# A change to a kernel

A Trainium2 kernel in raw Bass. Each change is traced through the code before it is run; then its result is given, and at the end why.

## The inputs

From the reference program:

~~~python
kernel_name = 'mk_seq_postln_d1_jaxref_r8_88af9b'
_drawn_inputs = setup_inputs
def setup_inputs(seed: int=0):
    np.random.seed(seed)
    _w = jnp.asarray
    def _L0_attn_setup():
        import jax, jax.numpy as jnp
        import numpy as np
        N_HEADS = 16
        MODEL_DIM = 128
        INPUT_DIM = 128
        HEAD_DIM = MODEL_DIM // N_HEADS
        key = jax.random.key(seed)
        k_x, k_wq, k_bq, k_wo, k_bo = jax.random.split(key, 5)
        B, S = (2, 256)
        x = jax.random.normal(k_x, (B, S, INPUT_DIM), dtype=jnp.float32)
        lim1 = 1.0 / np.sqrt(INPUT_DIM)
        w_qkv = jax.random.uniform(k_wq, (INPUT_DIM, 3 * MODEL_DIM), minval=-lim1, maxval=lim1, dtype=jnp.float32)
        b_qkv = jax.random.uniform(k_bq, (3 * MODEL_DIM,), minval=-lim1, maxval=lim1, dtype=jnp.float32)
        lim2 = 1.0 / np.sqrt(MODEL_DIM)
        w_out = jax.random.uniform(k_wo, (MODEL_DIM, MODEL_DIM), minval=-lim2, maxval=lim2, dtype=jnp.float32)
        b_out = jax.random.uniform(k_bo, (MODEL_DIM,), minval=-lim2, maxval=lim2, dtype=jnp.float32)
        return {'x': x, 'w_qkv': w_qkv, 'b_qkv': b_qkv, 'w_out': w_out, 'b_out': b_out}
    _L0_attn_in = _L0_attn_setup()
    def _L0_ffn_setup():
        import jax, jax.numpy as jnp
        import numpy as np
        D_MODEL, FF_DIM = (128, 256)
        N_SHARED, N_ROUTED, TOP_K = (1, 8, 2)
        BATCH, SEQ = (2, 256)
        key = jax.random.key(seed)
        ks = jax.random.split(key, 8)
        init = lambda k, shape: jax.random.normal(k, shape, jnp.float32) * 0.02
        x = jax.random.normal(ks[0], (BATCH, SEQ, D_MODEL), jnp.float32)
        Wg = init(ks[1], (D_MODEL, N_ROUTED))
        Ws1 = init(ks[2], (D_MODEL, FF_DIM))
        Ws3 = init(ks[3], (D_MODEL, FF_DIM))
        Ws2 = init(ks[4], (FF_DIM, D_MODEL))
        We1 = init(ks[5], (N_ROUTED, D_MODEL, FF_DIM))
        We3 = init(ks[6], (N_ROUTED, D_MODEL, FF_DIM))
        We2 = init(ks[7], (N_ROUTED, FF_DIM, D_MODEL))
        return {'x': x, 'Wg': Wg, 'Ws1': Ws1, 'Ws3': Ws3, 'Ws2': Ws2, 'We1': We1, 'We3': We3, 'We2': We2}
    _L0_ffn_in = _L0_ffn_setup()
    _d = {'L0_attn_x': _L0_attn_in['x'], 'L0_attn_w_qkv': _L0_attn_in['w_qkv'], 'L0_attn_b_qkv': _L0_attn_in['b_qkv'], 'L0_attn_w_out': _L0_attn_in['w_out'], 'L0_attn_b_out': _L0_attn_in['b_out'], 'L0_ffn_Wg': _L0_ffn_in['Wg'], 'L0_ffn_Ws1': _L0_ffn_in['Ws1'], 'L0_ffn_Ws3': _L0_ffn_in['Ws3'], 'L0_ffn_Ws2': _L0_ffn_in['Ws2'], 'L0_ffn_We1': _L0_ffn_in['We1'], 'L0_ffn_We3': _L0_ffn_in['We3'], 'L0_ffn_We2': _L0_ffn_in['We2']}
    _x0 = _d['L0_attn_x']
    _d['L0_attn_x'] = jax.random.normal(jax.random.fold_in(jax.random.key(seed), 1), (8, 512, 128), dtype=_x0.dtype)
    del _x0
    return _d
def setup_inputs(seed=0):
    import zlib
    import numpy as np
    out = dict(_drawn_inputs(seed))
    spreads = {}
    factors = {'L0_attn_w_qkv': 3.569,
     'L0_attn_b_qkv': 6.055,
     'L0_attn_w_out': 3.353,
     'L0_ffn_Wg': 8.0,
     'L0_ffn_Ws1': 8.0,
     'L0_ffn_Ws3': 8.0,
     'L0_ffn_Ws2': 8.0,
     'L0_ffn_We1': 8.0,
     'L0_ffn_We3': 8.0,
     'L0_ffn_We2': 8.0}
    for name, (base, spread) in spreads.items():
        noise = np.random.default_rng([zlib.crc32(name.encode()), seed]).standard_normal(out[name].shape)
        drawn = base * np.exp(spread * noise) if base else spread * noise
        out[name] = jnp.asarray(drawn.astype(out[name].dtype))
    for name, factor in factors.items():
        out[name] = (out[name] * factor).astype(out[name].dtype)
    return out
~~~

## The kernel

This version passes the check below. Parts that the changes do not touch are left out, as marked.

~~~python
from collections import namedtuple
from contextlib import ExitStack
import concourse.bass as bass
from concourse import mybir
F32 = mybir.dt.float32
F32R = mybir.dt.float32r
BF16 = mybir.dt.bfloat16
I32 = mybir.dt.int32
ALU = mybir.AluOpType
ACT = mybir.ActivationFunctionType
AX = mybir.AxisListType
P = 128
EPS = 1e-5
TOP_K = 2
class Jobs:
    def __init__(self, batches):
        self.quads = 4 * batches
        self.batches = batches
        self.index = {}
        n = 0
        for s in range(-4, self.quads + 4):
            for at in range(8):
                for kind in self.at(s // 4, s % 4, at):
                    self.index[kind, s] = n
                    n += 1
        self.total = n
        self.period = self.index["mT", 12] - self.index["mT", 8]
# ... lines 28 to 50 left out
    def number(self, kind, b, i):
        if isinstance(b, int):
            return self.index[kind, 4 * b + i]
        return b * self.period + (self.index[kind, 8 + i] - 2 * self.period)
def layer(nc, x, w_qkv, b_qkv, w_out, b_out, wg, ws1, ws3, ws2, we1, we3, we2, out):
    B, S, D = x.shape
    E, _, F = we1.shape
    NC = 16
    HD = D // NC
    NCH = S // P
    QUADS = B * S // P
    TILES = QUADS
    SCALE = 1.0 / float(HD) ** 0.5
    KR = 9 * HD
    PR = 3 * HD
    K_ROWS = [(0, 0, 3), (PR, 1, 3), (PR + 2 * HD, 0, 1), (2 * PR, 2, 3), (2 * PR + HD, 0, 2)]
    STACK_DMAS = 3 + len(K_ROWS)
    KM = KR + 2
    NE = E + 1
    SLOTS = TILES * TOP_K + E
    ROW = D + 2
    NFC = F // P
    NBUF = 8
    assert SLOTS % NBUF == 0 and SLOTS % 8 == 0
    jobs = Jobs(B)
    SETUP_STEPS = 4
    CLEARS = 7
    ALONE = (mybir.EngineType.Pool, mybir.EngineType.SP)
    ctx = ExitStack()
    with ctx:
        def sb(name, shape, dt=F32):
            return ctx.enter_context(nc.sbuf_tensor(name, shape, dt))
        def psum(name, shape):
            return ctx.enter_context(nc.psum_tensor(name, shape, F32))
        def sem(name):
            return ctx.enter_context(nc.semaphore(name))
        parts_dram = nc.dram_tensor("parts_dram", (2, 2, 4, 3, P, 32), BF16).ap()
        x1_dram = nc.dram_tensor("x1_dram", (TILES * P, D), F32).ap()
        slots_dram = nc.dram_tensor("slots_dram", (SLOTS * P, ROW), F32).ap()
        y2_dram = nc.dram_tensor("y2_dram", (1 + TILES * P * TOP_K, D), F32).ap()
# ... lines 91 to 129 left out
        half = sb("half", [P, NCH])
# ... lines 131 to 144 left out
        before = sb("before", [P, NCH, E])
        count = sb("count", [P, E, NCH])
# ... lines 147 to 158 left out
        slot = sb("slot", [P, TOP_K, NCH])
# ... lines 160 to 211 left out
        CLEARED = 16 * (SLOTS // 8)
        CONSTS = 11
        high_done = sem("high_done")
        low_done = sem("low_done")
        SPLITS = [(QUADS - 2, at) for at in (1, 3, 5, 7)] + [(QUADS - 1, at) for at in (1, 3, 5, 6, 7)]
        ROUTE_STEPS = 44
        CHOSEN = 14
        PLACED = 38
        def need(eng, s, value):
            if isinstance(value, int) and value <= 0:
                return
            eng.wait_ge(s, value)
            if not isinstance(value, int) and eng.engine in ALONE:
                eng.sem_inc(passed, 1)
        def has(b, i, ahead):
            return not isinstance(b, int) or 0 <= 4 * b + i + ahead < QUADS
        def finishing(b):
            return not isinstance(b, int) or 1 <= b <= B
        def routing(b):
            return not isinstance(b, int) or 2 <= b <= B
        def run_stages(eng, stage):
            for s in range(-4, 8):
                stage(s // 4, s % 4)
            with eng.Fori(2, B - 1) as b:
                for i in range(4):
                    stage(b, i)
            for s in range(QUADS - 4, QUADS + 1):
                stage(s // 4, s % 4)
        def choose(dve, b, at):
            def done(n):
                dve.wait_ge(route_step, ROUTE_STEPS * b + n)
            def per_tile(ap):
                return ap[:, :, None].broadcast_to([P, NCH, E])
# ... lines 245 to 281 left out
            else:
# ... lines 283 to 287 left out
                dve.scalar_tensor_tensor(rows[:, :, :, D + 1].rearrange("p t j -> p j t"), top[:],
                                         1.0 / (1 + TOP_K), tot[:, None, :].broadcast_to([P, TOP_K, NCH]),
                                         ALU.mult, ALU.mult).then_inc(route_step, 1)
        def read_counts(dve, b, bank, read):
            dve.wait_ge(route_step, ROUTE_STEPS * b + 17)
            dve.tensor_copy(before[:], bank[:, 0:NCH * E].rearrange("p (t e) -> p t e", e=E)) \
               .then_inc(route_step, 1)
            dve.wait_ge(route_step, ROUTE_STEPS * b + 18)
            dve.tensor_copy(count[:], bank[:, NCH * E:2 * NCH * E].rearrange("p (t e) -> p e t", e=E)) \
               .then_inc(read, 1)
        def read_counts_job(dve, b):
            n = jobs.number("counts", b, 1)
            dve.wait_ge(job_ready, n + 1)
            read_counts(dve, b - 2, shared, job_read)
            dve.wait_ge(job_read, n + 1)
        def place(dve, b, at):
            def done(n):
                dve.wait_ge(route_step, ROUTE_STEPS * b + n)
            def per_expert(ap):
                return ap[:, :, None].broadcast_to([P, E, NCH])
            def by_tile(ap):
                return ap[:, None, :].broadcast_to([P, NCH, E])
            if at == 0:
# ... lines 311 to 314 left out
                dve.tensor_tensor(fits[:], per_expert(room[:]), limits[:, None, :].broadcast_to([P, E, NCH]),
                                  ALU.add).then_inc(route_step, 1)
                done(19)
                dve.tensor_tensor(held2[:], held[:], cum[:, :, NCH - 1], ALU.add).then_inc(route_step, 1)
                done(21)
                dve.tensor_tensor(fits[:], per_expert(held2[:]), fits[:], ALU.is_gt).then_inc(route_step, 1)
                done(22)
                dve.tensor_reduce(more[:], fits[:], AX.X, ALU.add).then_inc(route_step, 1)
                dve.tensor_tensor(cum[:], cum[:], count[:], ALU.subtract).then_inc(route_step, 1)
            elif at == 1:
                done(23)
                dve.tensor_tensor_scan(ends[:], ones[:, 0:E], more[:], 0.0, ALU.mult, ALU.add) \
                   .then_inc(route_step, 1)
                done(24)
                dve.tensor_tensor(cum[:], cum[:], per_expert(held[:]), ALU.add).then_inc(route_step, 1)
                done(25)
                dve.tensor_scalar(ends[:], ends[:], end[:, 0:1], None, ALU.add).then_inc(route_step, 1)
                done(26)
                dve.tensor_tensor(pos[:], before[:], cum[:].rearrange("p e t -> p t e"), ALU.add) \
                   .then_inc(route_step, 1)
            elif at == 2:
# ... lines 336 to 342 left out
                done(30)
                dve.tensor_tensor(pos[:], pos[:], by_tile(shift[:]), ALU.add).then_inc(route_step, 1)
                done(31)
                dve.tensor_tensor(shift2[:], shift2[:], shift[:], ALU.subtract).then_inc(route_step, 1)
            elif at == 3:
                done(33)
                dve.tensor_tensor(tmp[:], tmp[:], by_tile(shift2[:]), ALU.mult).then_inc(route_step, 1)
                done(34)
                dve.tensor_tensor(pos[:], pos[:], tmp[:], ALU.add).then_inc(route_step, 1)
                done(35)
                dve.tensor_tensor(sel[:], hot[:], pos[:, None].broadcast_to([P, TOP_K, NCH, E]), ALU.mult) \
                   .then_inc(route_step, 1)
                done(36)
                dve.tensor_reduce(slot[:], sel[:], AX.X, ALU.add).then_inc(route_step, 1)
                done(37)
                dve.tensor_copy(slot_i[:], slot[:]).then_inc(route_step, 1)
            else:
                dve.scalar_tensor_tensor(shift2[:], more[:], 0.0, shift2[:], ALU.is_gt, ALU.mult) \
                   .then_inc(route_step, 1)
                done(39)
                dve.tensor_tensor(shift[:], shift[:], shift2[:], ALU.add).then_inc(route_step, 1)
                dve.scalar_tensor_tensor(room[:], more[:], float(P), room[:], ALU.mult, ALU.add) \
                   .then_inc(route_step, 1)
                dve.tensor_copy(held[:], held2[:]).then_inc(route_step, 1)
                dve.tensor_copy(end[:], ends[:, E - 1:E]).then_inc(route_step, 1)
                dve.tensor_copy(all_ends[:, bass.ds(b, 1), :], ends[:, None, :]).then_inc(route_step, 1)
                done(ROUTE_STEPS)
        def copy_rows(pool, b):
            need(pool, x1_done, b + 1)
            need(pool, scattered, CLEARED + 16 * NCH * TOP_K * b)
            for j in range(TOP_K):
                pool.tensor_copy(rows[:, :, j, 0:D], x1[:]).then_inc(rows_done, 1)
            need(pool, ids_done, b)
            pool.tensor_copy(rows[:, :, :, D].bitcast(I32), ids_i[:]).then_inc(rows_done, 1)
            need(pool, rows_done, 3 * (b + 1))
            pool.tensor_scalar(ids_i[:], ids_i[:], NCH * P * TOP_K, None, ALU.add).then_inc(ids_done, 1)
        def scatter_rows(pool, b, copies):
            need(pool, route_step, ROUTE_STEPS * b + PLACED)
            for n in copies:
                t, j = divmod(n, TOP_K)
                pool.indirect_dma_start(slots_dram, bass.IndirectOffsetOnAxis(ap=slot_i[:, j, t:t + 1], axis=0),
                                        rows[:, t, j, :], None).then_inc(scattered, 16)
        def count_rows(pe, bank):
            both_flat = both[:].rearrange("p t e -> p (t e)")
            pe.matmul(bank[:, 0:NCH * E], lower[:], both_flat, start=True, stop=True)
            return pe.matmul(bank[:, NCH * E:2 * NCH * E], ones[:], both_flat, start=True, stop=True)
# ... lines 389 to 436 left out
        def act_job(act, kind, b, i):
# ... lines 438 to 441 left out
            elif kind == "qkv":
# ... lines 443 to 449 left out
                if has(b, i, 1):
                    need(act, v_ready, q + 1)
                    last = act.activation(v_raw[:].rearrange("p h c d -> p (h c d)"), shared[:, 2 * P:3 * P],
                                          ACT.Copy)
                last.then_inc(job_read, 1)
            elif kind == "oT":
                act.activation(valsT[:], shared[:], ACT.Copy).then_inc(job_read, 1)
# ... lines 457 to 462 left out
        def dve_job(dve, kind, b, i):
# ... lines 464 to 476 left out
            elif kind == "mT":
                need(dve, m_loaded, 32 * (q + 1))
                dve.tensor_scalar(m2[:, 0, :], shared[0:16, 0:P], -1.0, None, ALU.mult).then_inc(msplit_step, 1)
                need(dve, msplit_step, q + 2)
                dve.scalar_tensor_tensor(m2[:, 1, :], shared[0:16, 0:P], -1.0, m2[:, 0, :], ALU.mult,
# ... lines 482 to 487 left out
        def statistics(dve, b, at):
            if at == 1:
                dve.wait_ge(job_read, jobs.number("proj", b, 2) + 1)
            if at in (1, 3):
                for c in range(at - 1, at + 1):
                    dve.bn_stats(stats[:, c, :], res[:, c, :]).then_inc(stats_done, 1)
            if at == 5:
                dve.wait_ge(stats_done, NCH * b)
                dve.sem_inc(passed, 1)
                for c in range(NCH):
                    dve.bn_aggr(mv[:, c, :], stats[:, c, :]).then_inc(mv_done, 1)
        def normalize(dve, b, at):
            if at == 1:
                dve.wait_ge(rstd_done, b)
                need(dve, x1_stored, 64 * (b - 1))
                need(dve, rows_done, 3 * (b - 1))
            if at in (1, 3):
                for c in range(at - 1, at + 1):
                    ins = dve.tensor_scalar(x1[:, c, :], res[:, c, :], mv[:, c, 0:1], rstd[:, c:c + 1],
                                            ALU.subtract, ALU.mult)
                if at == 3:
                    ins.then_inc(x1_done, 1)
        def deviation(pool, b):
            need(pool, mv_done, NCH * b)
            pool.tensor_scalar(veps[:], mv[:, :, 1], EPS, None, ALU.add).then_inc(veps_done, 1)
            need(pool, veps_done, b)
            pool.tensor_tensor(rstd[:], veps[:], half[:], ALU.pow).then_inc(rstd_done, 1)
        def store_x1(sp, b):
            need(sp, x1_done, b)
            for low in range(4):
                sp.dma_start(x1_perm[b - 1, low], x1[32 * low:32 * low + 32]).then_inc(x1_stored, 16)
# ... lines 519 to 522 left out
        out_rows = out.rearrange("b (p c) d -> b p (c d)", p=P)
        def repeated(ap, n):
            return bass.AP(tensor=ap.tensor, offset=ap.offset, ap=[[0, n]] + [list(d) for d in ap.ap])
        xsum = prob[:, 0].rearrange("p h c t -> p (h c t)")[:, 0:TILES * D].rearrange("p (b c d) -> p b c d", b=B, d=D)
        x1_loaded = [sem(f"x1_loaded{n}") for n in range(B)]
        def load_x1(sp, n):
            sp.dma_start(xsum[:, n].rearrange("p c d -> p (c d)"), x1_rows[n]).then_inc(x1_loaded[n], 16)
# ... lines 530 to 534 left out
        def turn_x(pe, b):
            pe.wait_ge(x1_loaded[b], 16)
            need(pe, xT_low_done, b)
            for c in range(NCH):
                ins = pe.transpose(xT_bank[:, c * P:(c + 1) * P], xsum[:, b, c, :], ident[:])
            ins.then_inc(xT_ready, 1)
        def x_high(act, b):
            act.wait_ge(xT_ready, b + 1)
            need(act, hT_ready, 4 * (b - 1))
            act.activation(ebT_high[:, b % 2, :], xT_bank, ACT.Copy).then_inc(xT_high_done, 1)
        def x_low(dve, b):
            dve.wait_ge(xT_high_done, b + 1)
            dve.tensor_tensor(ebT_low[:, b % 2, :], xT_bank, ebT_high[:, b % 2, :].bitcast(F32), ALU.subtract) \
               .then_inc(xT_low_done, 1)
        def attention_sync(sp):
            sp.dma_start(w_raw[:], w_qkv.rearrange("i (c k d) -> i c k d", k=3, d=HD)).then_inc(qkv_loaded, 16)
            def load_x(b, i):
                if has(b, i, 2):
                    bb, ii = (b, i - 2) if i > 1 else (b - 1, i + 2)
                    need(sp, job_ready, jobs.number("xT", bb, ii) + 1)
                sp.dma_start(xin[:, i % 2, :], x_rows[bass.ds((4 * b + i + 4) * P, P), :]).then_inc(x_loaded[i % 2], 16)
            load_x(-1, 0)
            load_x(-1, 1)
# ... lines 558 to 567 left out
            def load_expert_weights(n):
                if n < 2:
                    w, at = (we1, we3)[n], w13[:, 0:E, n, :]
                    sp.dma_start(at, w.rearrange("e d f -> d e f")).then_inc(experts_loaded, 16)
                elif n < 2 + NFC:
                    c = n - 2
                    sp.dma_start(w2[:, 0:E, c, :], we2[:, c * P:(c + 1) * P, :].rearrange("e f d -> f e d")) \
                      .then_inc(experts_loaded, 16)
                elif n == 2 + NFC:
                    sp.dma_start(w13[:, E, 0, :], ws1).then_inc(experts_loaded, 16)
                    sp.dma_start(w13[:, E, 1, :], ws3).then_inc(experts_loaded, 16)
                    sp.dma_start(w2[:, E], ws2.rearrange("(c f) d -> f c d", f=P)).then_inc(experts_loaded, 16)
# ... lines 580 to 623 left out
        def attention_gpsimd(pool):
# ... lines 625 to 631 left out
            SCATTERED_AT = {(2, 1): range(3), (3, 0): range(3, 5), (3, 1): range(5, 8)}
            def scattering(b):
                return routing(b) and not (isinstance(b, int) and b == B)
            def columns_of_blanks():
                pool.wait_ge(cleared, CLEARS)
                pool.memset(v[:, :, :, :, HD:HD + 1], 1.0).then_inc(blank_done, 1)
                pool.memset(blank[:, D:D + 1].bitcast(I32), 2 * TOP_K * TILES * P).then_inc(blank_done, 1)
            def clear_slots(n):
                pool.wait_ge(blank_done, 2)
                pool.dma_start(slots_dram[n * 8 * P:(n + 1) * 8 * P, :].rearrange("(p r) d -> p r d", p=P),
                               blank[:, None, :].broadcast_to([P, 8, ROW])).then_inc(scattered, 16)
            def stage(b, i):
                q = 4 * b + i
# ... lines 645 to 665 left out
                if has(b, i, 1):
# ... lines 667 to 669 left out
                    pool.tensor_tensor(v[:, (i + 1) % 2, :, :, 0:HD], v_raw[:],
                                       bv[:, None].broadcast_to([P, 4, NCH, HD]), ALU.add).then_inc(v_ready, 1)
                if routing(b) and i == 0:
                    copy_rows(pool, b - 2)
# ... lines 674 to 685 left out
            def routing_constants():
# ... lines 687 to 689 left out
                for low in range(4):
                    pool.wait_ge(const_done, 3 + low)
                    pool.iota(ids_i[32 * low:32 * low + 32], pattern=[[TOP_K * 4, NCH], [1, TOP_K]],
                              base=1 + TOP_K * low, channel_multiplier=TOP_K * NC).then_inc(const_done, 1)
                pool.wait_ge(const_done, 7)
                pool.affine_select(out=lower[:], in_=ones[:], compare_op=ALU.is_gt, fill=0.0, base=0,
                                   pattern=[[1, P]], channel_multiplier=-1).then_inc(const_done, 1)
                pool.tensor_copy(iota_e[:], iota_i[:]).then_inc(const_done, 1)
                pool.tensor_scalar(limits[:], iota_i[:, 0:NCH], float(P), None, ALU.mult).then_inc(const_done, 1)
                pool.memset(after_tile0[:, :, 0:1], 0.0).then_inc(const_done, 1)
            run_stages(pool, stage)
# ... lines 701 to 728 left out
        def attention_vector(dve):
            def split_weights(e):
                dve.wait_ge(experts_loaded, 16 * 7)
                dve.tensor_copy(w13_high[:, e], w13[:, e]).then_inc(high_done, 1)
                dve.wait_ge(high_done, e + 1)
                dve.tensor_tensor(w13_low[:, e], w13[:, e], w13_high[:, e].bitcast(F32), ALU.subtract) \
                   .then_inc(low_done, 1)
# ... lines 736 to 767 left out
            dve.memset(ks[64:96, 1], 1.0).then_inc(ones_set, 1)
            dve.memset(half[:], -0.5).then_inc(cleared, 1)
            for state in (held, room, shift, end):
                dve.memset(state[:], 0.0).then_inc(cleared, 1)
# ... lines 772 to 782 left out
                def score_a(at, c):
                    if has(b, i, 2):
                        st, j, qc = (i + 2) % 4, at // 2, at % 2 * 2 + c
                        if c == 0:
                            need(pe, max_done, 8 * (q + 2) + at - 1)
                        ins = pe.matmul(scoreA[:, at % 2, c], qs[0:KR, st, j, qc * P:(qc + 1) * P],
                                        ks[0:KR, st, j, :], start=True, stop=True)
                        if c == 1:
                            ins.then_inc(a_ready, 1)
                def score_b(at, c):
                    if has(b, i, 0):
                        j, kc = at // 2, at % 2 * 2 + c
                        if at == 0 and c == 0:
                            pe.wait_ge(m_loaded, 32 * (q + 1))
                        need(pe, exp_done, 16 * q + 2 * at + c - 1)
                        pe.matmul(scoreB[:, c], ks[0:KM, i, j, kc * P:(kc + 1) * P], qs[0:KM, i, j, :],
                                  start=True, stop=True).then_inc(b_ready, 1)
# ... lines 800 to 848 left out
        fmv = lb([4, 2])
        fve = lb([4])
        fneg = lb([4])
        frs = lb([4])
        fmr = lb([4])
        owner = lb([1])
        late_owner = shared[0:1, 0:P]
        BESIDE = {0: ("counts", "valsT"), 1: ("oT",), 2: ("proj",), 7: ("x1T",), 8: ("gate",)}
        COUNT_AT, OWNER_AT = 16, 24
        STAGE_OF = {"counts": 1, "valsT": 1, "oT": 1, "proj": 2, "x1T": 3, "gate": 3}
        early = prob[:, 0].rearrange("p h c t -> p (h c t)")
        yb = early[:, TILES * D:TILES * D + 2 * 4 * TOP_K * D].rearrange("p (b c j d) -> p b c j d", b=2, c=4, j=TOP_K)
        z = early[:, TILES * D + 2 * 4 * TOP_K * D:][:, 0:2 * 4 * D].rearrange("p (b c d) -> p b c d", b=2, c=4)
        y2_rows = y2_dram[1:1 + TOP_K * TILES * P, :].rearrange("(b p c j) d -> b p (c j d)", p=P, c=NCH, j=TOP_K)
        STEPS = 4 * B
        G = SLOTS // NBUF
# ... lines 865 to 871 left out
        siluT_done = sem("siluT_done")
        gatedT_done = sem("gatedT_done")
        ys_ready = sem("ys_ready")
        sum_done = sem("sum_done")
        h_gT_ready = sem("h_gT_ready")
        y_ebT_ready = sem("y_ebT_ready")
        ebT_high_done = sem("ebT_high_done")
        vector_done = sem("vector_done")
        silu_done = sem("silu_done")
        y_done = sem("y_done")
        y_stored = [sem(f"y_stored{n}") for n in range(NBUF)]
        yb_loaded = [sem(f"yb_loaded{r}") for r in range(2)]
        pair_done = sem("pair_done")
        z_done = sem("z_done")
        fstats_done = sem("fstats_done")
        fmv_done = sem("fmv_done")
        fve_done = sem("fve_done")
        frs_done = sem("frs_done")
        fmr_done = sem("fmr_done")
        norm_done = sem("norm_done")
        out_stored = [sem(f"out_stored{r}") for r in range(2)]
        Group = namedtuple("Group", "k m odd")
        Batch = namedtuple("Batch", "n slot uses")
        def run_blocks(eng, block):
            def group(m, odd):
                for r in range(NBUF):
                    block(Group(2 * m + odd, m, odd), r)
            for k in range(G + 4):
                group(k // 2, k % 2)
        def ended(g, back):
            if isinstance(g.k, int) and not 0 <= g.k - back < B:
                return None
            odd = (g.odd - back) % 2
            return Batch(g.k - back, odd, g.m + (g.odd - back) // 2)
        AHEAD = 3
        def vector_count(n, copied, multiplied, turned):
            return AHEAD + 3 * n - min(n, 2) - max(n - (SLOTS - AHEAD), 0) + (n >= 2 and copied) + multiplied \
                + (n < SLOTS - AHEAD and turned)
        def y_ebT_count(n):
            return AHEAD + n + 1
        def copied_count(n):
            return vector_count(n + 2, True, False, False) if n + 2 < SLOTS else \
                vector_count(SLOTS - 1, True, True, True) + n + 2 - (SLOTS - 1)
        def gated_count(n):
            return vector_count(n, True, True, False)
        def low_count(n):
            return n + 1 if n < AHEAD else vector_count(n - AHEAD, True, True, True)
        def exists(k, r, back=0):
            return not isinstance(k, int) or 0 <= NBUF * k + r - back < SLOTS
# ... lines 921 to 924 left out
        def ebT_bank(r):
            return scoreA[:, 1, r % 2, 0:P]
        def h_bank(r):
            return scoreA[:, 0, r % 2, :]
        def gT_bank(r):
            return (pvp, shared)[r % 2][:, 0:F]
        def y_bank(r):
            return scoreB[:, r % 2, 0:D]
        def moe_gpsimd(pool):
            pool.wait_ge(pv_done, QUADS)
            pool.iota(block_no_i[:], pattern=[[0, 1]], base=0, channel_multiplier=1).then_inc(late_const, 1)
            pool.memset(turn[:], 1.0).then_inc(late_const, 1)
            pool.wait_ge(late_const, 2)
            pool.tensor_copy(block_no[:], block_no_i[:]).then_inc(late_const, 1)
            pool.memset(turn[:, :, E - 1:E], float(1 - E)).then_inc(late_const, 1)
            deviation(pool, B)
            scatter_rows(pool, B - 2, range(NCH * TOP_K))
            copy_rows(pool, B - 1)
            scatter_rows(pool, B - 1, range(NCH * TOP_K))
            def final_deviation(n):
                need(pool, fve_done, 2 * (n + 1))
                need(pool, norm_done, 4 * n)
                pool.tensor_tensor(frs[:], fve[:], half[:], ALU.pow).then_inc(frs_done, 1)
                need(pool, frs_done, n + 1)
                pool.tensor_tensor(fmr[:], fneg[:], frs[:], ALU.mult).then_inc(fmr_done, 1)
            def block(g, r):
                k = g.k
                n = NBUF * k + r
                if r == 0 and ended(g, 4):
                    final_deviation(ended(g, 4).n)
                if not exists(k, r):
                    return
                at = NBUF * g.odd + r
                need(pool, block_loaded[at], 16 * (g.m + 1))
                need(pool, y_done, n + 1)
                pool.indirect_dma_start(y2_dram, bass.IndirectOffsetOnAxis(ap=eb[:, at, D:D + 1].bitcast(I32), axis=0),
                                        yo[:, r, :], None, bounds_check=TOP_K * TILES * P, oob_is_err=False) \
                    .then_inc(y_stored[r], 16)
            run_blocks(pool, block)
        def moe_sync(sp):
            store_x1(sp, B)
            sp.wait_ge(x1_stored, 64 * B)
            load_x1(sp, B - 1)
            sp.wait_ge(scattered, CLEARED + 16 * TILES * TOP_K)
            def load_pairs(batch):
                need(sp, pair_done, 4 * (batch.n - 1))
                sp.dma_start(yb[:, batch.slot].rearrange("p c j d -> p (c j d)"),
                             y2_rows[batch.n] if isinstance(batch.n, int) else
                             y2_rows[bass.ds(batch.n, 1)].rearrange("b p x -> (b p) x")).then_inc(yb_loaded[batch.slot], 16)
            def block(g, r):
                k = g.k
                n = NBUF * k + r
                if exists(k, r) or isinstance(k, int) and k <= G + 1:
                    need(sp, y_stored[r], 16 * (k - 1))
                if exists(k, r):
                    at = NBUF * g.odd + r
                    sp.dma_start(eb[:, at, :], slots_dram[bass.ds(n * P, P), :]).then_inc(block_loaded[at], 16)
                if r == NBUF - 1 and ended(g, 3):
                    load_pairs(ended(g, 3))
            run_blocks(sp, block)
            for slot in range(2):
                sp.wait_ge(out_stored[slot], 16 * (B // 2))
        def moe_vector(dve):
            def beside(n):
                if n == 0:
                    read_counts_job(dve, B)
                    dve_job(dve, "valsT", B, 1)
                elif n in (1, 2):
                    place(dve, B - 2, n - 1)
                elif n == 3:
                    dve_job(dve, "proj", B, 2)
                    statistics(dve, B, 1)
                elif n == 4:
                    statistics(dve, B, 3)
                    statistics(dve, B, 5)
                elif n == 5:
                    place(dve, B - 2, 2)
                elif n == 6:
                    normalize(dve, B, 1)
                    normalize(dve, B, 3)
                elif n in (7, 8):
                    place(dve, B - 2, n - 4)
                elif n == 9:
                    dve.wait_ge(job_read, jobs.number("gate", B, 3) + 1)
                    choose(dve, B - 1, 0)
                elif n in range(10, 17):
                    choose(dve, B - 1, n - 9)
                elif n == 17:
                    dve.wait_ge(counts_ready, 1)
                    read_counts(dve, B - 1, shared, counts_read)
                    dve.wait_ge(counts_read, 1)
                elif n in range(18, 23):
                    place(dve, B - 1, n - 18)
                elif n == OWNER_AT - 1:
                    dve.wait_ge(late_const, 4)
                    dve.scalar_tensor_tensor(passed_ends[:], all_ends[:], block_no[:, 0:1], turn[:], ALU.is_le,
                                             ALU.mult).then_inc(owner_done, 1)
                    dve.wait_ge(owner_done, 1)
                    dve.tensor_reduce(owner[:], passed_ends[:].rearrange("p b e -> p (b e)"), AX.X, ALU.add) \
                       .then_inc(owner_done, 1)
                elif n == OWNER_AT + 1:
                    dve.wait_ge(owner_ready, 1)
                    dve.tensor_copy(owner_i[0:1, :], late_owner).then_inc(routed, 1)
            def add_shared(b):
                dve.wait_ge(ys_ready, b + 1)
                dve.scalar_tensor_tensor(xsum[:, b], ys_bank.rearrange("p (c d) -> p c d", d=D), 1.0 / (1 + TOP_K),
                                         xsum[:, b], ALU.mult, ALU.add).then_inc(sum_done, 1)
            for n in range(STEPS):
                b, c = n // 4, n % 4
                if c == 0 and b >= 2:
                    add_shared(b - 2)
                if c % 2:
# ... lines 1037 to 1039 left out
                    dve.tensor_tensor(gatedT_shared[:, b % 2, c // 2, :], hT[:, c], silu_shared[:, c // 2, :],
                                      ALU.mult).then_inc(gatedT_done, 1)
                if c == 2 and b + 1 < B:
                    x_low(dve, b + 1)
                beside(n)
            def ebT_rest(r, n):
                dve.wait_ge(ebT_high_done, n + 1)
                need(dve, h_gT_ready, n - 3)
                dve.tensor_tensor(ebT_lows[:, r % 4], ebT_bank(r), ebT_highs[:, r % 4].bitcast(F32), ALU.subtract) \
                   .then_inc(vector_done, 1)
            add_shared(B - 2)
            add_shared(B - 1)
            for n in range(3):
                ebT_rest(n, n)
            def add_pair(batch, c):
                n, slot, uses = batch
                if c == 0:
                    need(dve, yb_loaded[slot], 16 * (uses + 1))
                    need(dve, out_stored[slot], 16 * uses)
                pairs = yb[:, slot]
                dve.tensor_tensor(z[:, slot, c], pairs[:, c, 0, :], pairs[:, c, 1, :], ALU.add).then_inc(pair_done, 1)
            def add_sum(batch, c):
                n = batch.n
                to = z[:, batch.slot, c]
                dve.wait_ge(pair_done, 4 * n + c + 1)
                dve.tensor_tensor(to, to, xsum[:, n, c] if isinstance(n, int) else
                                  xsum[:, bass.ds(n, 1), c].rearrange("p b d -> p (b d)"), ALU.add).then_inc(z_done, 1)
            def final_statistics(batch, c):
                dve.wait_ge(z_done, 4 * batch.n + c + 1)
                dve.sem_inc(passed, 1)
                dve.bn_stats(fst[:, c, :], z[:, batch.slot, c, :]).then_inc(fstats_done, 1)
            def final_mean(batch, c):
                n = batch.n
                dve.wait_ge(fstats_done, 4 * n + c + 1)
                if c == 0:
                    need(dve, fve_done, 2 * n)
                dve.sem_inc(passed, 1)
                dve.bn_aggr(fmv[:, c, :], fst[:, c, :]).then_inc(fmv_done, 1)
                if c == 3:
                    dve.wait_ge(fmv_done, 4 * n + 4)
                    need(dve, fmr_done, n)
                    dve.tensor_scalar(fve[:], fmv[:, :, 1], EPS, None, ALU.add).then_inc(fve_done, 1)
                    dve.tensor_scalar(fneg[:], fmv[:, :, 0], -1.0, None, ALU.mult).then_inc(fve_done, 1)
            def beside_block(g, r):
                before_last, this = ended(g, 4), ended(g, 3)
                if r == 0 and before_last:
                    final_mean(before_last, 3)
                if this:
                    if 1 <= r <= 4:
                        add_sum(this, r - 1)
                    if r <= 3:
                        add_pair(this, r)
                    if r >= 5:
                        final_mean(this, r - 5)
                    if r >= 4:
                        final_statistics(this, r - 4)
            dve.wait_ge(sum_done, B)
            def block(g, r):
                k = g.k
                n = NBUF * k + r
                if exists(k, r, 2):
                    dve.wait_ge(h_gT_ready, n + 1)
                    if n >= 6:
                        dve.wait_ge(y_ebT_ready, y_ebT_count(n - 2))
                    dve.tensor_copy(gatedT[:, (r - 2) % 4, :], gT_bank(r - 2)).then_inc(vector_done, 1)
                if exists(k, r):
                    dve.wait_ge(silu_done, n + 1)
                    need(dve, h_gT_ready, n - 1)
                    dve.tensor_tensor(gated[:, r % 4, :], h_bank(r)[:, F:2 * F], silu[:, r % 2, :], ALU.mult) \
                       .then_inc(vector_done, 1)
                if exists(k, r, -3):
                    ebT_rest(r + 3, n + 3)
                beside_block(g, r)
            run_blocks(dve, block)
        def moe_scalar(act):
            for n in range(STEPS):
                b, c = n // 4, n % 4
                if c % 2 == 0:
                    act.wait_ge(hT_ready, n + 1)
                    need(act, gatedT_done, 2 * (b - 1) + c // 2 + 1)
                    act.activation(silu_shared[:, c // 2, :], hT[:, c], ACT.Silu).then_inc(siluT_done, 1)
                if c == 1 and b + 1 < B:
                    x_high(act, b + 1)
                for kind in BESIDE.get(n, ()):
                    if kind in ("oT", "x1T", "gate"):
                        act_job(act, kind, B, STAGE_OF[kind])
            def ebT_round(r, n):
                act.wait_ge(y_ebT_ready, n + 1)
                need(act, h_gT_ready, n - 3)
                act.activation(ebT_highs[:, r % 4], ebT_bank(r), ACT.Copy).then_inc(ebT_high_done, 1)
            for n in range(3):
                ebT_round(n, n)
            def final_normalize(batch, c):
                need(act, fmr_done, batch.n + 1)
                at = z[:, batch.slot, c, :]
                act.activation(at, at, ACT.Identity, scale=frs[:, c:c + 1], bias=fmr[:, c:c + 1]).then_inc(norm_done, 1)
            def store_out(batch):
                need(act, norm_done, 4 * (batch.n + 1))
                act.dma_start(out_rows[batch.n] if isinstance(batch.n, int) else
                              out_rows[bass.ds(batch.n, 1)].rearrange("b p x -> (b p) x"),
                              z[:, batch.slot].rearrange("p c d -> p (c d)")).then_inc(out_stored[batch.slot], 16)
            NORMALIZED_AT = {4: (0,), 5: (1,), 6: (2, 3)}
            def block(g, r):
                k = g.k
                n = NBUF * k + r
                if exists(k, r):
                    act.wait_ge(h_gT_ready, n + 1)
                    if n >= 2:
                        act.wait_ge(vector_done, gated_count(n - 2))
                    act.activation(silu[:, r % 2, :], h_bank(r)[:, 0:F], ACT.Silu).then_inc(silu_done, 1)
                if exists(k, r, 4):
                    c = (r - 4) % NBUF
                    at = NBUF * ((g.odd + (r - 4) // NBUF) % 2) + c
                    act.wait_ge(y_ebT_ready, y_ebT_count(n))
                    need(act, y_stored[c], 16 * (k if r >= 4 else k - 1))
                    act.activation(yo[:, c, :], y_bank(r), ACT.Copy,
                                   scale=eb[:, at, D + 1:D + 2]).then_inc(y_done, 1)
                if exists(k, r, -3):
                    ebT_round(r + 3, n + 3)
                if ended(g, 4):
                    for c in NORMALIZED_AT.get(r, ()):
                        final_normalize(ended(g, 4), c)
                    if r == NBUF - 1:
                        store_out(ended(g, 4))
            run_blocks(act, block)
        def moe_tensor(pe):
            experts = {}
            def load_experts(k):
                if k < G:
                    registers = [pe.alloc_register(f"expert{k}_{r}") for r in range(NBUF)]
                    pe.reg_load(registers, owner_i[0:1, NBUF * k:NBUF * (k + 1)])
                    for r, register in enumerate(registers):
                        experts[NBUF * k + r] = pe.snap(register, donate=True, min_val=0, max_val=E - 1)
            w13_parts = [w[:].rearrange("p e k f -> p (e k f)") for w in (w13_high, w13_low)]
            w2_flat = w2[:].rearrange("p e c d -> p (e c d)")
            def beside(n):
                for kind in BESIDE.get(n, ()):
                    pe_job(pe, kind, B, STAGE_OF[kind])
                if n == COUNT_AT:
                    pe.wait_ge(job_read, jobs.total)
                    pe.wait_ge(route_step, ROUTE_STEPS * (B - 1) + CHOSEN)
                    count_rows(pe, shared).then_inc(counts_ready, 1)
                if n == OWNER_AT:
                    pe.wait_ge(counts_read, 1)
                    pe.wait_ge(owner_done, 2)
                    pe.transpose(late_owner, owner[:, 0:1], ident[:]).then_inc(owner_ready, 1)
            def shared_results(b, tiles):
                if tiles[0] == 0:
                    pe.wait_ge(gatedT_done, 2 * b + 2)
                    need(pe, sum_done, b)
                for t in tiles:
                    for f in range(NFC):
                        ins = pe.matmul(ys_bank[:, t * P:(t + 1) * P],
                                        gatedT_shared[:, b % 2, f, t * P:(t + 1) * P], w2[:, E, f, :],
                                        start=(f == 0), stop=(f == NFC - 1))
                if tiles[-1] == NCH - 1:
                    ins.then_inc(ys_ready, 1)
# ... lines 1197 to 1212 left out
            def turn_block(g, r, n):
                at = (NBUF * g.odd + r) % (2 * NBUF)
                pe.wait_ge(block_loaded[at], 16 * (g.m + (NBUF * g.odd + r) // (2 * NBUF) + 1))
                if n >= 2:
                    pe.wait_ge(vector_done, low_count(n - 2))
                pe.transpose(ebT_bank(r), eb[:, at, 0:D], ident[:]).then_inc(y_ebT_ready, 1)
# ... lines 1219 to 1223 left out
            def block(g, r):
                k = g.k
                n = NBUF * k + r
                if exists(k, r):
                    e = experts[n]
                    pe.wait_ge(vector_done, max(low_count(n), gated_count(n - 2) if n >= 2 else 0,
                                                copied_count(n - 4) if n >= 4 else 0))
                    high, low = (w[:, bass.ds(e * 2 * F, 2 * F)] for w in w13_parts)
                    h = h_bank(r)
                    pe.matmul(h, ebT_highs[:, r % 4], high, start=True, stop=False)
                    pe.matmul(h, ebT_highs[:, r % 4], low, start=False, stop=False)
                    ins = pe.matmul(h, ebT_lows[:, r % 4], high, start=False, stop=True)
                    if r == NBUF // 2:
                        load_experts(k + 1)
                if exists(k, r, 2):
                    if not exists(k, r):
                        pe.wait_ge(vector_done, gated_count(n - 2))
                    for c in range(NFC):
                        ins = pe.transpose(gT_bank(r - 2)[:, c * P:(c + 1) * P],
                                           gated[:, (r - 2) % 4, c * P:(c + 1) * P], ident[:])
                if n < SLOTS + 2:
                    ins.then_inc(h_gT_ready, 1)
                if exists(k, r, 4):
                    e = experts.pop(n - 4)
                    if not exists(k, r):
                        pe.wait_ge(vector_done, copied_count(n - 4))
                    need(pe, y_done, n - 5)
                    for c in range(NFC):
                        ins = pe.matmul(y_bank(r), gatedT[:, (r - 4) % 4, c * P:(c + 1) * P],
                                        w2_flat[:, bass.ds(e * NFC * D + c * D, D)],
                                        start=(c == 0), stop=(c == NFC - 1))
                    if not exists(k, r, -3):
                        ins.then_inc(y_ebT_ready, 1)
                if exists(k, r, -3):
                    turn_block(g, r + 3, n + 3)
# ... lines 1259 to 1261 left out
            def _(sp):
                attention_sync(sp)
                moe_sync(sp)
            @program.gpsimd
            def _(pool):
                attention_gpsimd(pool)
                moe_gpsimd(pool)
            @program.scalar
            def _(act):
                attention_scalar(act)
                moe_scalar(act)
            @program.vector
            def _(dve):
                attention_vector(dve)
                moe_vector(dve)
            @program.tensor
            def _(pe):
                attention_tensor(pe)
                moe_tensor(pe)
_INS = ["L0_attn_x", "L0_attn_w_qkv", "L0_attn_b_qkv", "L0_attn_w_out", "L0_attn_b_out", "L0_ffn_Wg", "L0_ffn_Ws1",
        "L0_ffn_Ws3", "L0_ffn_Ws2", "L0_ffn_We1", "L0_ffn_We3", "L0_ffn_We2"]
def kernel(**inputs):
# ... lines 1284 to 1288 left out
    for name in _INS:
        a = np.ascontiguousarray(inputs[name])
        arrays[f"in_{name}"] = a
        args.append(nc.dram_tensor(f"in_{name}", a.shape, mybir.dt.from_np(a.dtype), kind="ExternalInput").ap())
    out = nc.dram_tensor("out", inputs["L0_attn_x"].shape, F32, kind="ExternalOutput").ap()
# ... lines 1294 to 1297 left out
~~~

## The check

Each version is built for the chip and then run in the instruction-level simulator with its race detector on. The run must end, and the outputs must be finite and agree with the reference within bounds. A version can fail by a data race, a semaphore race, a deadlock, NaN or inf, wrong values, a read of memory that it has not written, or a refusal by the build. The simulator fills memory that was never written with NaN and refuses most reads of bytes that still belong to an earlier tile.

## Change 1, to the kernel above

~~~diff
--- before.py
+++ after.py
@@ -881,6 +881,7 @@
         y_done = sem("y_done")
         y_stored = [sem(f"y_stored{n}") for n in range(NBUF)]
         yb_loaded = [sem(f"yb_loaded{r}") for r in range(2)]
+        last_half_loaded = sem("last_half_loaded")
         pair_done = sem("pair_done")
         z_done = sem("z_done")
         fstats_done = sem("fstats_done")
@@ -941,17 +942,18 @@
             scatter_rows(pool, B - 2, range(NCH * TOP_K))
             copy_rows(pool, B - 1)
             scatter_rows(pool, B - 1, range(NCH * TOP_K))
-            def final_deviation(n):
-                need(pool, fve_done, 2 * (n + 1))
+            def final_deviation(n, tiles, count):
+                lo, hi = tiles[0], tiles[-1] + 1
+                need(pool, fve_done, 2 * count)
                 need(pool, norm_done, 4 * n)
-                pool.tensor_tensor(frs[:], fve[:], half[:], ALU.pow).then_inc(frs_done, 1)
-                need(pool, frs_done, n + 1)
-                pool.tensor_tensor(fmr[:], fneg[:], frs[:], ALU.mult).then_inc(fmr_done, 1)
+                pool.tensor_tensor(frs[:, lo:hi], fve[:, lo:hi], half[:, lo:hi], ALU.pow).then_inc(frs_done, 1)
+                need(pool, frs_done, count)
+                pool.tensor_tensor(fmr[:, lo:hi], fneg[:, lo:hi], frs[:, lo:hi], ALU.mult).then_inc(fmr_done, 1)
             def block(g, r):
                 k = g.k
                 n = NBUF * k + r
-                if r == 0 and ended(g, 4):
-                    final_deviation(ended(g, 4).n)
+                if r == 0 and ended(g, 4) and ended(g, 4).n < B - 1:
+                    final_deviation(ended(g, 4).n, range(NCH), ended(g, 4).n + 1)
                 if not exists(k, r):
                     return
                 at = NBUF * g.odd + r
@@ -961,6 +963,8 @@
                                         yo[:, r, :], None, bounds_check=TOP_K * TILES * P, oob_is_err=False) \
                     .then_inc(y_stored[r], 16)
             run_blocks(pool, block)
+            for h in range(2):
+                final_deviation(B - 1, range(2 * h, 2 * h + 2), B + h)
         def moe_sync(sp):
             store_x1(sp, B)
             sp.wait_ge(x1_stored, 64 * B)
@@ -968,9 +972,11 @@
             sp.wait_ge(scattered, CLEARED + 16 * TILES * TOP_K)
             def load_pairs(batch):
                 need(sp, pair_done, 4 * (batch.n - 1))
-                sp.dma_start(yb[:, batch.slot].rearrange("p c j d -> p (c j d)"),
-                             y2_rows[batch.n] if isinstance(batch.n, int) else
-                             y2_rows[bass.ds(batch.n, 1)].rearrange("b p x -> (b p) x")).then_inc(yb_loaded[batch.slot], 16)
+                to = yb[:, batch.slot].rearrange("p c j d -> p (c j d)")
+                width = NCH * TOP_K * D if batch.n < B - 1 else NCH * TOP_K * D // 2
+                for at in range(0, NCH * TOP_K * D, width):
+                    sp.dma_start(to[:, at:at + width], y2_rows[batch.n][:, at:at + width]) \
+                      .then_inc(yb_loaded[batch.slot] if at == 0 else last_half_loaded, 16)
             def block(g, r):
                 k = g.k
                 n = NBUF * k + r
@@ -982,8 +988,8 @@
                 if r == NBUF - 1 and ended(g, 3):
                     load_pairs(ended(g, 3))
             run_blocks(sp, block)
-            for slot in range(2):
-                sp.wait_ge(out_stored[slot], 16 * (B // 2))
+            sp.wait_ge(out_stored[0], 16 * (B // 2))
+            sp.wait_ge(out_stored[1], 16 * (B // 2 + 1))
         def moe_vector(dve):
             def beside(n):
                 if n == 0:
@@ -1068,20 +1074,25 @@
                 dve.wait_ge(z_done, 4 * batch.n + c + 1)
                 dve.sem_inc(passed, 1)
                 dve.bn_stats(fst[:, c, :], z[:, batch.slot, c, :]).then_inc(fstats_done, 1)
-            def final_mean(batch, c):
+            def variance_and_mean(n, tiles):
+                lo, hi = tiles[0], tiles[-1] + 1
+                dve.wait_ge(fmv_done, 4 * n + hi)
+                need(dve, fmr_done, n)
+                dve.tensor_scalar(fve[:, lo:hi], fmv[:, lo:hi, 1], EPS, None, ALU.add).then_inc(fve_done, 1)
+                dve.tensor_scalar(fneg[:, lo:hi], fmv[:, lo:hi, 0], -1.0, None, ALU.mult).then_inc(fve_done, 1)
+            def final_aggregate(batch, c):
                 n = batch.n
                 dve.wait_ge(fstats_done, 4 * n + c + 1)
                 if c == 0:
                     need(dve, fve_done, 2 * n)
                 dve.sem_inc(passed, 1)
                 dve.bn_aggr(fmv[:, c, :], fst[:, c, :]).then_inc(fmv_done, 1)
+            def final_mean(batch, c):
+                final_aggregate(batch, c)
                 if c == 3:
-                    dve.wait_ge(fmv_done, 4 * n + 4)
-                    need(dve, fmr_done, n)
-                    dve.tensor_scalar(fve[:], fmv[:, :, 1], EPS, None, ALU.add).then_inc(fve_done, 1)
-                    dve.tensor_scalar(fneg[:], fmv[:, :, 0], -1.0, None, ALU.mult).then_inc(fve_done, 1)
+                    variance_and_mean(batch.n, range(NCH))
             def beside_block(g, r):
-                before_last, this = ended(g, 4), ended(g, 3)
+                before_last, this = (batch if batch and batch.n < B - 1 else None for batch in (ended(g, 4), ended(g, 3)))
                 if r == 0 and before_last:
                     final_mean(before_last, 3)
                 if this:
@@ -1111,6 +1122,20 @@
                     ebT_rest(r + 3, n + 3)
                 beside_block(g, r)
             run_blocks(dve, block)
+            last = Batch(B - 1, (B - 1) % 2, (B - 1) // 2)
+            for h in range(2):
+                tiles = range(2 * h, 2 * h + 2)
+                if h == 1:
+                    dve.wait_ge(last_half_loaded, 16)
+                for c in tiles:
+                    add_pair(last, c)
+                for c in tiles:
+                    add_sum(last, c)
+                for c in tiles:
+                    final_statistics(last, c)
+                for c in tiles:
+                    final_aggregate(last, c)
+                variance_and_mean(B - 1, tiles)
         def moe_scalar(act):
             for n in range(STEPS):
                 b, c = n // 4, n % 4
@@ -1129,8 +1154,8 @@
                 act.activation(ebT_highs[:, r % 4], ebT_bank(r), ACT.Copy).then_inc(ebT_high_done, 1)
             for n in range(3):
                 ebT_round(n, n)
-            def final_normalize(batch, c):
-                need(act, fmr_done, batch.n + 1)
+            def final_normalize(batch, c, count):
+                act.wait_ge(fmr_done, count)
                 at = z[:, batch.slot, c, :]
                 act.activation(at, at, ACT.Identity, scale=frs[:, c:c + 1], bias=fmr[:, c:c + 1]).then_inc(norm_done, 1)
             def store_out(batch):
@@ -1156,12 +1181,20 @@
                                    scale=eb[:, at, D + 1:D + 2]).then_inc(y_done, 1)
                 if exists(k, r, -3):
                     ebT_round(r + 3, n + 3)
-                if ended(g, 4):
+                if ended(g, 4) and ended(g, 4).n < B - 1:
                     for c in NORMALIZED_AT.get(r, ()):
-                        final_normalize(ended(g, 4), c)
+                        final_normalize(ended(g, 4), c, ended(g, 4).n + 1)
                     if r == NBUF - 1:
                         store_out(ended(g, 4))
             run_blocks(act, block)
+            last = Batch(B - 1, (B - 1) % 2, (B - 1) // 2)
+            for h in range(2):
+                for c in range(2 * h, 2 * h + 2):
+                    final_normalize(last, c, B + h)
+                act.wait_ge(norm_done, 4 * (B - 1) + 2 * h + 2)
+                act.dma_start(out_rows[B - 1][:, 2 * h * D:2 * (h + 1) * D],
+                              z[:, last.slot, 2 * h:2 * h + 2].rearrange("p c d -> p (c d)")) \
+                   .then_inc(out_stored[last.slot], 16)
         def moe_tensor(pe):
             experts = {}
             def load_experts(k):
~~~

### Trace

1. The diff, hunk by hunk:
 - A new semaphore `last_half_loaded`.
 - Pool: `final_deviation(n, tiles, count)` works on columns `lo:hi` of `frs`, `fve`, `fmr`, `fneg`, `half`. Batch B-1 leaves the block loop for two calls after it.
 - SP: `load_pairs` splits the last batch into two DMAs, the second on `last_half_loaded`. The final wait on `out_stored[1]` becomes `16 * (B // 2 + 1)`.
 - DVE: `final_mean` is split into `final_aggregate` and `variance_and_mean`. `beside_block` skips batch B-1, and a tail handles it in halves.
 - ACT: `final_normalize` takes a count. Batch B-1 moves to a tail with two half stores.

2. Constants. x is (8, 512, 128), so B=8, NCH=4, TILES=32, SLOTS=32*2+8=72, G=9. `run_blocks` goes k=0..12 with plain ints. `ended(g,4)` gives n=k-4 for k=4..11, and `ended(g,3)` gives n=k-3 for k=3..10. For n=7 through `ended(g,3)`: k=10, m=5, odd=0, slot=(0-3)%2=1, uses=5+(-3)//2=3. The tail's `Batch(B - 1, (B - 1) % 2, (B - 1) // 2)` is (7,1,3), the same triple.

3. Do the conditions drop or double a batch? Pool runs n=0..6 at k=4..10 with count n+1, then n=7 twice. On DVE, `this` covers n=0..6 at k=3..9 and `before_last` covers n=0..6 at k=4..10. The generator yields two values and tests `batch and` first, so None is safe. ACT runs n=0..6 at k=4..10. Each batch is handled once.

4. SP loads. For n=0: width 1024, one DMA, `range(0, 1024, 1024)`. For n=3 the same. For n=7: width 512, at=0 and 512. at=0 raises `yb_loaded[1]` from 48 (batches 1, 3, 5) to 64. at=512 raises `last_half_loaded` to 16. Are the stored rows complete? At k=10 `k <= G + 1` holds, so `need(sp, y_stored[r], 16 * (k - 1))` waits for 144 on each r, nine stores each, before `load_pairs` at r=7. Slot 1 was last read by batch 5's pairs, and `need(sp, pair_done, 4 * (batch.n - 1))` is 24, batches 0..5. The wait covers both DMAs, since both are issued after it.

5. Which half does DVE read? `pairs[:, c, j]` lies at c*256+j*128, so c=0,1 is columns 0..511, the first DMA, and c=2,3 the second. The first half waits through `add_pair` at c=0 for `yb_loaded[1]` at 16*4=64. The second waits for `last_half_loaded` at 16. Could partial increments mislead? The Trainium skill's DMA page says only the full 16 means all data landed, and that two in-flight DMAs sharing a semaphore can deceive. Here the halves have separate semaphores, and batch 5's load was already waited out by DVE, so the suspicion closes.

6. DVE tail, h=0. Before it, `pair_done`, `z_done`, `fstats_done`, `fmv_done` are 28 in total and `fve_done` is 14. `add_pair` 0,1 leads to `pair_done` 30; `add_sum` waits 29, 30. `final_statistics` waits `z_done` 29, 30. `final_aggregate` waits `fstats_done` 29, 30, and at c=0 `fve_done` 14. `variance_and_mean` waits `fmv_done` 28+2=30 and `fmr_done` 7, then brings `fve_done` to 16. With h=1: pairs 31, 32, sums 31, 32, stats 31, 32, `fmv_done` 32, `fve_done` 18. Every wait names a value that earlier instructions reach.

7. Overwrites on DVE. z slot 1 held batch 5; `need(dve, out_stored[slot], 16 * uses)` waits 48, its three stores. `fst` for batch 6 was read by `bn_aggr`, and `variance_and_mean(6)` waited `fmv_done` 28 at k=10. `fmv` of batch 6 was read by the two `tensor_scalar`, closed by `fve_done` 14 at c=0; c=2 and c=3 follow that wait on the same engine. `fve` and `fneg` of batch 6 were read by Pool, closed by `fmr_done` 7, whose instruction itself waited for `frs_done`.

8. In h=1, do `fve[:, 2:4]` and `fneg[:, 2:4]` collide with Pool reading half 0? Pool reads columns 0:2 only. `fmv[:, 2:4]` is likewise apart from half 0's reads, and z tiles 2,3 are apart from tiles 0,1 that ACT normalizes and stores. No overlapping bytes.

9. Pool tail. h=0, count 8: `fve_done` 16, `norm_done` 28, then `frs[:, 0:2]`, `frs_done` 8, `fmr[:, 0:2]`, `fmr_done` 8. h=1, count 9: `fve_done` 18, then `frs[:, 2:4]`, `fmr_done` 9. Could `fve_done` 16 be met by a second-half increment? DVE issues half 1 later, and each `variance_and_mean` gives two increments in sequence, the second half's after several waits on its own results. `norm_done` 28 comes from batches 0..6, four each; batch 7's increments need `fmr_done` 8, so they cannot fill it. In h=1 the value may already be 30, which is harmless, since the same engine already observed 28.

10. ACT tail. `fmr_done` 8 releases c=0,1 and 9 releases c=2,3. `frs` is covered through the `frs_done` wait in front of `fmr`. `bn_stats` has finished with z tiles 0,1 because `fve_done` 16 follows `fmv_done` 30, which follows `fstats_done` 30. Half stores wait `norm_done` 30 and 32. Destination `out_rows[7][:, 0:256]` and `[256:512]` match sources [P,2,128] flattened. A plain DMA from ACT is legal by the Trainium skill's DMA page.

11. Final SP waits. `out_stored[0]`: batches 0,2,4,6, 64. `out_stored[1]`: 48 plus two halves, 80 = 16*5. These two halves share one semaphore in flight, the pattern warned of in step 5. Is an intermediate total used? No: DVE's last wait there is 48, issued before either half exists, and SP needs the whole 80.

12. Deadlock chain: SP loads 7 at k=10 without depending on any tail; DVE tail needs loads, `fmr_done` 7 and `out_stored[1]` 48, all from loops. Pool tail needs DVE; ACT tail needs Pool; SP needs ACT. No cycle.

13. Operand legality. Two-column slices of fp32 SBUF tensors keep the engines and instruction kinds already used. `half` is [P, 4], all -0.5, set long before. `last`, `tiles`, `h` are locals. The total semaphore count cannot be formed from the printed lines; one is added. Left-out parts of `moe_vector` and `moe_tensor` do not decide these sums.

14. Weighing: no fault was found. The riskiest access is the second half of `yb` in slot 1, closed by `dve.wait_ge(last_half_loaded, 16)`; next is the shared `out_stored[1]`, closed by waiting for its full 80. The forecast is that the version runs to the end with the same values.

Verdict before the run: it passes the check (chance of passing: 94 in 100).

### Result

The version passed the check. It also gave the right result on a Trainium2 chip.

## Why change 1 passed

A near version failed with a semaphore race:

~~~text
SemaphoreRace: DVE (I-5573) waits for semaphore $197 yb_loaded1 >= 64, which can be met by SP (I-718) (incremented it to 64) and also by SP (I-719) (incremented it to 80): on hardware the wait may pass after either.
~~~

From that version to this one:

~~~diff
--- before.py
+++ after.py
@@ -882,4 +882,5 @@
         y_stored = [sem(f"y_stored{n}") for n in range(NBUF)]
         yb_loaded = [sem(f"yb_loaded{r}") for r in range(2)]
+        last_half_loaded = sem("last_half_loaded")
         pair_done = sem("pair_done")
         z_done = sem("z_done")
@@ -976,5 +977,5 @@
                 for at in range(0, NCH * TOP_K * D, width):
                     sp.dma_start(to[:, at:at + width], y2_rows[batch.n][:, at:at + width]) \
-                      .then_inc(yb_loaded[batch.slot], 16)
+                      .then_inc(yb_loaded[batch.slot] if at == 0 else last_half_loaded, 16)
             def block(g, r):
                 k = g.k
@@ -1125,5 +1126,6 @@
             for h in range(2):
                 tiles = range(2 * h, 2 * h + 2)
-                dve.wait_ge(yb_loaded[last.slot], 16 * (last.uses + 1 + h))
+                if h == 1:
+                    dve.wait_ge(last_half_loaded, 16)
                 for c in tiles:
                     add_pair(last, c)
~~~

The riskiest place is the split load of batch 7. With `B` = 8, `load_pairs` issues two DMAs back to back. The Trainium skill's DMA page says two DMAs are not ordered and that an intermediate count on a shared semaphore does not show which bytes have landed. `.then_inc(yb_loaded[batch.slot] if at == 0 else last_half_loaded, 16)` gives each half its own semaphore. Batches 1, 3 and 5 leave `yb_loaded[1]` at 48, so the first half alone takes it to 64, which `add_pair` awaits at c = 0. The second half is read only after `dve.wait_ge(last_half_loaded, 16)`.

The near version sent both increments to `yb_loaded[batch.slot]` and waited for `16 * (last.uses + 1 + h)`, which is 64 and then 80 with `uses` = 3. The message names that wait, `yb_loaded1 >= 64`, and SP's two increments to 64 and 80 (I-718, I-719). Part of the second DMA's 16 could fill the count while the first half was still landing. The message says that on hardware the wait may pass after either increment, and that page gives the rule: one semaphore per in-flight slot.

`out_stored[1]` also takes two half stores, but the only wait that needs them is for their full total of 80.

The trace in hindsight. The forecast was right. Steps 4 and 5 decided it: 48 + 16 = 64 for the first half, a separate 16 for the second, matched to columns 0..511 and 512..1023. Step 5 named the partial-count danger that the near version then showed. Step 11 tested the same pattern on `out_stored[1]`, where 48 + 32 = 80 is awaited whole. The semaphore total in step 13 was left open because of unprinted lines; the build and the chip run settle that it fits. The chip result also agrees with the values of the half-width stores in step 10.

To carry over. When a change splits one DMA into two that are in flight together, check each wait on their semaphore: a wait for less than the combined total needs a separate semaphore for each part, unless each increment it does not count is ordered after the wait or after the increments it counts, while a wait for the full total may share one.
